# A change to a kernel

A Trainium2 kernel in raw Bass. Each change is traced through the code before it is run; then its result is given, and at the end why.

## The inputs

From the reference program:

~~~python
kernel_name = 'mk_decoder_preln_d2_seqx_r4_e7abf7'
~~~

The reference program's inputs, by name, type and shape:

~~~text
x: float32 [4, 512, 512]
ctx_1024: float32 [4, 512, 256]
L0_attn_in_proj_w: float32 [2048, 512]
L0_attn_conv_w: float32 [1024, 4]
L0_attn_conv_b: float32 [1024]
L0_attn_x_proj_w: float32 [160, 1024]
L0_attn_dt_ln_w: float32 [128]
L0_attn_B_ln_w: float32 [16]
L0_attn_C_ln_w: float32 [16]
L0_attn_dt_proj_w: float32 [1024, 128]
L0_attn_dt_bias: float32 [1024]
L0_attn_A_log: float32 [1024, 16]
L0_attn_D_skip: float32 [1024]
L0_attn_out_proj_w: float32 [512, 1024]
L0_xattn_Wq: float32 [512, 2048]
L0_xattn_Wk: float32 [256, 2048]
L0_xattn_Wv: float32 [256, 2048]
L0_xattn_Wo: float32 [2048, 512]
L0_xattn_gq: float32 [128]
L0_xattn_gk: float32 [128]
L0_ffn_gate_w: float32 [8, 512]
L0_ffn_W: float32 [512, 512]
L0_ffn_atoms: float32 [64, 4096]
L0_ffn_expert_atom_weights: float32 [8, 64]
L0_ffn_importance: float32 [8, 4096]
L0_ffn_mask_idx: int32 [4096]
L1_attn_Wq: float32 [512, 512]
L1_attn_Wk: float32 [512, 512]
L1_attn_Wv: float32 [512, 512]
L1_attn_Wo: float32 [512, 512]
L1_xattn_Wq: float32 [512, 512]
L1_xattn_bq: float32 [512]
L1_xattn_Wk: float32 [256, 512]
L1_xattn_bk: float32 [512]
L1_xattn_Wv: float32 [256, 512]
L1_xattn_bv: float32 [512]
L1_xattn_Wkv_dca: float32 [256, 1024]
L1_xattn_bkv_dca: float32 [1024]
L1_xattn_qn_w: float32 [32]
L1_xattn_qn_b: float32 [32]
L1_xattn_kn_w: float32 [32]
L1_xattn_kn_b: float32 [32]
L1_xattn_kn_dca_w: float32 [32]
L1_xattn_kn_dca_b: float32 [32]
L1_xattn_Wo: float32 [512, 512]
L1_xattn_bo: float32 [512]
L1_ffn_gate_w: float32 [12, 512]
L1_ffn_w1: float32 [12, 64, 512]
L1_ffn_w2: float32 [12, 512, 64]
L1_ffn_w3: float32 [12, 64, 512]
~~~

## The kernel

This version passes the check below. Parts that the changes do not touch are left out, as marked.

~~~python
import math
from contextlib import ExitStack, contextmanager
import numpy as np
import concourse.bass as bass
from concourse import mybir
F32 = mybir.dt.float32
BF16 = mybir.dt.bfloat16
I32 = mybir.dt.int32
U32 = mybir.dt.uint32
ALU = mybir.AluOpType
ACT = mybir.ActivationFunctionType
AX_X = mybir.AxisListType.X
ABSMAX = bass.bass_isa.ReduceOp.absmax
ds = bass.ds
P = 128
NB = 4
S = 512
H = 512
T = NB * S
# ... lines 20 to 24 left out
def section(nc, *names):
    with ExitStack() as ctx:
        sems = [ctx.enter_context(nc.semaphore(n, num=FIRST_SEM + k)) for k, n in enumerate(names)]
# ... lines 28 to 33 left out
    def after(self, ins):
        ins.then_inc(self.sem, 1)
        self.n += 1
        self.eng.wait_ge(self.sem, self.n)
# ... lines 38 to 43 left out
def rsqrt(dve, own, r, v, t, steps=3):
# ... lines 45 to 48 left out
        own.after(dve.scalar_tensor_tensor(out=t, in0=t, scalar=-0.5, in1=v, op0=ALU.mult, op1=ALU.mult))
        own.after(dve.scalar_tensor_tensor(out=r, in0=t, scalar=1.5, in1=r, op0=ALU.add, op1=ALU.mult))
def constants(nc, ident, identb):
    with section(nc, "const_pool", "const_dve") as (block, s_pool, s_dve):
        @block.gpsimd
        def _(pool):
            pool.memset(ident[:], 0.0).then_inc(s_pool, 1)
            pool.wait_ge(s_pool, 1)
            pool.affine_select(out=ident[:], in_=ident[:], compare_op=ALU.not_equal, fill=1.0, base=0,
                               pattern=[[-1, P]], channel_multiplier=1).then_inc(s_pool, 1)
# ... lines 59 to 62 left out
def norm_all(nc, tag, xa, xT, ident, quant=None, loads=(), rows=None, gate=None, keep=None):
    NT, R = NB * TT, 4
    RX = NT if rows is not None or keep is not None else R
    GR = 1 if quant is not None else 2
    by_act = [t for t in range(NT) if (t % 2 if GR == 1 else t < NT // 2)]
    with ExitStack() as ctx:
# ... lines 69 to 77 left out
        with section(nc, f"nm_lg_{tag}", f"nm_le_{tag}", f"nm_xn_{tag}", f"nm_tr_{tag}", f"nm_own_{tag}", f"nm_rs_{tag}", f"nm_ap_{tag}",
# ... lines 79 to 81 left out
            def _(sp):
# ... lines 83 to 86 left out
                if rows is not None:
                    for t in range(NT):
                        sp.wait_ge(s_xn, t + 1)
                        sp.dma_start(rows[t * P:(t + 1) * P, :], xn[:, t, :]).then_inc(s_row, 16)
                    sp.wait_ge(s_row, 16 * NT)
# ... lines 92 to 96 left out
            def _(dve):
# ... lines 98 to 101 left out
                def rounded(t):
# ... lines 103 to 105 left out
                    dve.tensor_scalar(v, v, MAGIC, MAGIC, ALU.add, ALU.subtract).then_inc(s_xn, 1)
# ... lines 107 to 183 left out
        self.xa, self.xT, self.xn, self.banks, self.ident, self.groups = xa, xT, xn, banks, ident, groups
# ... lines 185 to 188 left out
        self.ring = xn.shape[1]
# ... lines 190 to 219 left out
DIN, RK, NS, KW = 1024, 128, 16, 4
# ... lines 221 to 224 left out
PAD = 4
# ... lines 226 to 229 left out
ST = NSP // P
CELLS = H * H
def mamba(nc, A, x_dram, xa, u, gate, owq, dtq, zero, rmw, soft, sgd, bcd, kv, gqk, ident, identb):
    with ExitStack() as ctx:
        def sb(name, shape, dt, c=ctx):
            return c.enter_context(nc.sbuf_tensor(name, shape, dt))
# ... lines 236 to 265 left out
def entry(nc, A, x_dram, xa, xq, u, gate, owq, dtq, wq, cw, cb, dtb, dsk, a_neg, lnw, mx, mxa, winv, wsc, kk, rmw, zero, ident, identb):
    table, locu, tot = rmw[:3]
    rows = CELLS // 4
    zeros = spread(zero[:], rows // P * NE0 // S)
    NT, R = NB * TT, 4
# ... lines 271 to 278 left out
    with ExitStack() as ctx:
        def sb(name, shape, dt=F32):
            return ctx.enter_context(nc.sbuf_tensor(name, shape, dt))
# ... lines 282 to 307 left out
        with section(nc, *(f"en_w{c}" for c in range(HC)), *(f"en_x{b}" for b in range(NB)), "en_aw", "en_idx", "en_idxb",
# ... lines 309 to 340 left out
            def _(pool):
                pool.memset(zero[:], 0.0).then_inc(s_zero, 1)
                pool.iota(spare[:], pattern=[[0, 1]], base=CELLS, channel_multiplier=1,
                          allow_small_or_imprecise_dtypes=True).then_inc(s_sp, 1)
# ... lines 345 to 348 left out
                pool.affine_select(out=low, in_=eq[:], compare_op=ALU.is_gt, fill=0.0, base=0,
                                   pattern=[[0, ST], [-1, P]], channel_multiplier=1).then_inc(s_low, 1)
# ... lines 351 to 418 left out
            def _(dve):
                own = Order(dve, s_own)
                def quantized(i, n, r, w, out):
# ... lines 422 to 427 left out
                    dve.tensor_scalar(out, n, MAGIC, MAGIC, ALU.add, ALU.subtract).then_inc(s_done, 1)
# ... lines 429 to 469 left out
                dve.tensor_tensor(eq[:], along(idxf[:], P), idxb.rearrange("p (i q) -> p i q", q=P),
                                  ALU.is_equal).then_inc(s_eq, 1)
# ... lines 472 to 526 left out
def add_cells(pool, rmw, s_sum, lo, hi):
    table, locu, tot, old, new, s_gather, s_scatter = rmw
    for k in range(lo, hi):
        if k:
            pool.wait_ge(s_scatter, 16 * k)
        pool.indirect_dma_start(old[:, k % 2, :], None, table,
                                bass.IndirectOffsetOnAxis(ap=locu[:, k:k + 1], axis=0)).then_inc(s_gather, 16)
        pool.wait_ge(s_gather, 16 * (k + 1))
        pool.tensor_tensor(new[:, k % 2, :], old[:, k % 2, :], tot[:, k, :], ALU.add).then_inc(s_sum, 1)
        pool.wait_ge(s_sum, k - lo + 1)
        pool.indirect_dma_start(table, bass.IndirectOffsetOnAxis(ap=locu[:, k:k + 1], axis=0),
                                new[:, k % 2, :], None).then_inc(s_scatter, 16)
def in_proj_conv(nc, A, xa, xq, wq, hs, u, gate, owq, dtq, dwq, xwq, sgd, rmw, cw, cb, mx, mxa, winv, wsc, kk,
# ... lines 540 to 547 left out
    with ExitStack() as ctx:
# ... lines 549 to 559 left out
        with section(nc, "ip_mm", "ip_round", "ip_done", "cv_diag_s", "ip_own", "ip_scaled", "ip_silu", "ip_sg0", "ip_sg1",
# ... lines 561 to 575 left out
            def _(pe):
                for k, (what, i) in enumerate(steps):
# ... lines 578 to 584 left out
                    for b in range(NB):
# ... lines 586 to 590 left out
                        else:
                            first = i * P + (DIN if what == "gate" else 0)
# ... lines 593 to 632 left out
            def _(dve):
# ... lines 634 to 646 left out
                def quantized(i):
# ... lines 648 to 650 left out
                    dve.tensor_scalar(out, n, MAGIC, MAGIC, ALU.add, ALU.subtract).then_inc(s_q, 1)
# ... lines 652 to 667 left out
                for k, (what, i) in enumerate(steps):
# ... lines 669 to 675 left out
                    if what == "hs":
                        to, v = hs[:, i, :, PAD:PAD + S], v.rearrange("p (b s) -> p b s", b=NB)
                    else:
                        to = (gate if what == "gate" else u)[:, i, :]
                    own.after(dve.tensor_scalar(to, v, MAGIC, 127.0, ALU.subtract, ALU.min))
                    dve.tensor_scalar(to, to, -128.0, None, ALU.max).then_inc(s_d, 1)
# ... lines 682 to 685 left out
def x_proj(nc, u, xwq, bct, dtq, lnw, kk, bcd, rmw, identb):
    with ExitStack() as ctx:
        def sb(name, shape, dt):
            return ctx.enter_context(nc.sbuf_tensor(name, shape, dt))
# ... lines 690 to 698 left out
        parts = ((0, RK), (RK, NS), (RK + NS, NS))
        with section(nc, "xp_mm", "xp_cp", "xp_q", "xp_tr", "xp_te", "xp_be", "xp_own", "xp_st", "xp_sum") as (
# ... lines 701 to 705 left out
            def _(sp):
                for b in range(NB):
                    sp.wait_ge(s_be, b + 1)
                    sp.dma_start(bcd[:, b * S:(b + 1) * S], bct[:, b * S:(b + 1) * S]).then_inc(s_st, 16)
                sp.wait_ge(s_st, 16 * NB)
# ... lines 711 to 746 left out
            def _(dve):
                own = Order(dve, s_own)
                for b in range(NB):
# ... lines 750 to 770 left out
                    dve.tensor_scalar(q[:, b % 2], x, MAGIC, None, ALU.subtract).then_inc(s_q, 1)
# ... lines 772 to 781 left out
def softplus(nc, xa, u, dtq, dwq, dtb, kk, soft, bcd, rmw):
    with ExitStack() as ctx:
        def sb(name, shape, dt=F32):
            return ctx.enter_context(nc.sbuf_tensor(name, shape, dt))
# ... lines 786 to 791 left out
        with section(nc, "sf_mm", "sf_rnd", "sf_t", "sf_v", "sf_av", "sf_e", "sf_c", "sf_ln", "sf_dt", "sf_du", "sf_own",
# ... lines 793 to 801 left out
            def _(sp):
                for m in range(2 * NS):
                    sp.dma_start(bc[:, m, :], bcd[m, 0:S].partition_broadcast(P)).then_inc(s_bc, 16)
                for b in range(NB):
                    for i in range(PAIRS):
                        n, k = b * PAIRS + i, b * CT + 2 * i
                        sp.wait_ge(s_dt, n + 1)
                        sp.dma_start(dtd[k:k + 2].rearrange("k p s -> p k s"), two(v, b, i)).then_inc(s_st[b % 2], 16)
                        sp.wait_ge(s_du, n + 1)
                        sp.dma_start(dud[k:k + 2].rearrange("k p s -> p k s"), two(e, b, i)).then_inc(s_st[b % 2], 16)
# ... lines 812 to 827 left out
            def _(act):
                def rounded(b):
                    for i in range(PAIRS):
                        n = b * PAIRS + i
                        act.wait_ge(s_mm, n + 1)
                        if b >= 2 and i == 0:
                            act.wait_ge(s_st[b % 2], 32 * PAIRS * (b // 2))
# ... lines 835 to 857 left out
            def _(dve):
                own = Order(dve, s_own)
                def clamped(b):
                    for i in range(PAIRS):
# ... lines 862 to 864 left out
                        dve.tensor_scalar(x, x, MAGIC, S_DT, ALU.subtract, ALU.mult).then_inc(s_t, 1)
                clamped(0)
                for b in range(NB):
                    for i in range(PAIRS):
# ... lines 869 to 871 left out
                        dve.tensor_tensor(c, two(e, b, i), c, ALU.subtract).then_inc(s_c, 1)
# ... lines 873 to 883 left out
GS = 3
POOL_C = (1, 3, 5)
TILES = NB * CT
DT, SG = 3, 2
def scan(nc, A, xa, u, gate, dsk, a_neg, soft, sgd, bcd, kv, ssk, ident):
# ... lines 889 to 892 left out
    with ExitStack() as ctx:
        def sb(name, shape, dt=F32):
            return ctx.enter_context(nc.sbuf_tensor(name, shape, dt))
# ... lines 896 to 910 left out
        dA = ctx.enter_context(nc.psum_tensor("sc_dA", [P, 2, NG, S], F32))
# ... lines 912 to 922 left out
        with section(nc, "st_dA", "st_dBu", "st_h", "st_g", "st_y", "st_u", "st_yg", "st_yr", "st_yq", "st_gp",
# ... lines 924 to 935 left out
            def _(sp):
# ... lines 937 to 946 left out
                def rows(b, m):
# ... lines 948 to 952 left out
                    for first in (m * NG, NS + m * NG):
                        sp.dma_start(bc[:, first:first + NG, :],
                                     bcd[first:first + NG, b * S:(b + 1) * S].partition_broadcast(P)).then_inc(s_bc[m], 16)
# ... lines 956 to 1139 left out
            def _(dve):
# ... lines 1141 to 1146 left out
                for c in range(N):
# ... lines 1148 to 1153 left out
                    to = g[:, c % GS] if m in POOL_C else dA[:, c % 2]
# ... lines 1155 to 1173 left out
def out_proj(nc, A, x_dram, xa, yq, owq, kk, ssk, rkd, xT, gqk, ident):
    R, GROUPS = 4, (0, 8, 14, 16)
    with ExitStack() as ctx:
        def sb(name, shape, dt):
            return ctx.enter_context(nc.sbuf_tensor(name, shape, dt))
# ... lines 1179 to 1184 left out
        with section(nc, "op_mm", "op_out", "op_own", "op_rk_s", "op_rk_st", "op_g2", *(f"op_x{b}" for b in range(NB)),
                     "nm_rs_c0", "nm_xn_c0", "nm_tr_c0", "nm_cp_c0") as (
                block, s_mm, s_out, s_own, s_rk, s_rkst, s_g2, *sems):
# ... lines 1188 to 1200 left out
            def _(pe):
                for t in range(NB * TT):
                    if t >= 4:
                        pe.wait_ge(s_out, t - 3)
# ... lines 1205 to 1220 left out
            def _(dve):
# ... lines 1222 to 1230 left out
                for t in range(NB * TT):
# ... lines 1232 to 1234 left out
                    dve.scalar_tensor_tensor(out=xa[:, t, :], in0=ps[:, t % 4, :], scalar=kk[:, W_OUT:W_OUT + 1],
                                             in1=xa[:, t, :], op0=ALU.mult, op1=ALU.add).then_inc(s_out, 1)
                    dve.wait_ge(s_out, t + 1)
# ... lines 1238 to 1242 left out
        def sb(name, shape, dt=F32):
            return ctx.enter_context(nc.sbuf_tensor(name, shape, dt))
# ... lines 1245 to 1434 left out
XR, YR, GR = 4, 3, 8
# ... lines 1436 to 1444 left out
def experts0(nc, A, d, spare, rows, parts, xa, ident, held, raw_kv):
    NTT = NB * TT
    NA = 2 * NTT
    TL = 2 * T // P + NE0 - 1
    with ExitStack() as ctx:
        def sb(name, shape, dt=F32):
            return ctx.enter_context(nc.sbuf_tensor(name, shape, dt))
        s_x = [held.enter_context(nc.semaphore(f"e0_x{q}")) for q in range(XR)]
        s_g = [held.enter_context(nc.semaphore(f"e0_g{q}")) for q in range(GR)]
        gw = sb("e0_gw", [P, HC, NE0])
        lps = ctx.enter_context(nc.psum_tensor("e0_lps", [P, S], F32))
# ... lines 1456 to 1470 left out
        yt = sb("e0_yt", [P, YR, H])
        gy = sb("e0_gy", [P, GR, H])
# ... lines 1473 to 1499 left out
        number = sb("e0_number", [P, TL])
        ids = sb("e0_ids", [P, TL], U32)
        cum = ctx.enter_context(nc.psum_tensor("e0_cum", [P, 2, NA * NE0], F32))
        whole = ctx.enter_context(nc.psum_tensor("e0_lst", [P, S], F32))
# ... lines 1504 to 1511 left out
        with section(nc, "nm_rs_a1", "nm_xn_a1", "nm_tr_a1", "nm_cp_a1", "k1_mm", "k1_ev", "k1_c0", "k1_c1", "k1_st0", "k1_st1", "k1_st2", "e0_it", "e0_M", "e0_cum", "e0_df", "e0_e2", "e0_rw", "e0_tei", "e0_low", "e0_lst",
# ... lines 1513 to 1520 left out
            def _(sp):
# ... lines 1522 to 1524 left out
                def following(b):
                    sp.wait_ge(s_kmm, 2 * TT * (b - 1))
                    for to, src in context(b):
                        sp.dma_start(to, src).then_inc(s_c[b % 2], 16)
# ... lines 1529 to 1531 left out
                for i in range(TL):
                    sp.wait_ge(s_ye, i + 1)
                    sp.dma_start(parts[i * P:(i + 1) * P, :], yt[:, i % YR, :]).then_inc(s_st[i % YR], 16)
# ... lines 1535 to 1538 left out
                for q in range(YR):
                    sp.wait_ge(s_st[q], 16 * len(range(q, TL, YR)))
# ... lines 1541 to 1543 left out
            def _(pool):
                own = Order(pool, s_ownp)
                pool.iota(it[:], pattern=[[0, NTT], [1, NE0]], base=0, channel_multiplier=0,
                          allow_small_or_imprecise_dtypes=True)
                pool.iota(slot_f[:], pattern=[[1, P]], base=0, channel_multiplier=0,
                          allow_small_or_imprecise_dtypes=True)
                pool.iota(tile_f[:], pattern=[[1, TL]], base=0, channel_multiplier=0,
                          allow_small_or_imprecise_dtypes=True)
                pool.iota(token[:], pattern=[[0, 2], [P, NTT]], base=0, channel_multiplier=0,
                          allow_small_or_imprecise_dtypes=True)
# ... lines 1554 to 1558 left out
                pool.affine_select(out=tri[:], in_=tri[:], compare_op=ALU.is_ge, fill=-1.0, base=0, pattern=[[1, P]],
                                   channel_multiplier=-1).then_inc(s_it, 1)
# ... lines 1561 to 1567 left out
                pool.wait_ge(s_row, 1)
                for q in range(YR):
                    pool.wait_ge(s_st[q], 16 * len(range(q, TL, YR)))
                for n in range(NA):
                    j, k = divmod(n, 2)
                    if n >= GR:
                        pool.wait_ge(s_out, n - GR + 1)
# ... lines 1575 to 1668 left out
            def _(dve):
# ... lines 1670 to 1675 left out
                for j in range(NTT):
# ... lines 1677 to 1680 left out
                for k in range(2):
                    ins = dve.tensor_tensor(M[:, k * NTT:(k + 1) * NTT, :], it[:], along(tf[:, :, k], NE0), ALU.is_equal)
                ins.then_inc(s_M, 1)
                dve.tensor_tensor(rw[:, 0, :], top[:, :, 1], top[:, :, 0], ALU.subtract).then_inc(s_df, 1)
# ... lines 1685 to 1688 left out
                own.after(dve.tensor_scalar(exi[:], pre[:, :, NA - 1], float(P - 1), None, ALU.add))
# ... lines 1690 to 1692 left out
                own.after(dve.tensor_tensor(ex[:, 2, :], ex[:, 1, :], ex[:, 0, :], ALU.subtract))
                own.after(dve.tensor_scalar(ex[:, 3, :], ex[:, 2, :], float(P), -1.0, ALU.mult, ALU.add))
# ... lines 1695 to 1703 left out
                own.after(dve.tensor_tensor(high[:, :, 1, :], spread(tile_f[:], NA), along(dst[:, 2, :], TL), ALU.is_equal))
# ... lines 1705 to 1707 left out
                for q in range(4):
                    lo, hi = q * NA // 4, (q + 1) * NA // 4
                    dve.tensor_tensor(low[:, lo:hi, :], spread(slot_f[:], hi - lo), along(dst[:, 1, lo:hi], P),
                                      ALU.is_equal).then_inc(s_low, 1)
                own.after(dve.tensor_tensor(te[:], along(tile_f[:], NE0), spread(ex[:, 1, :], TL), ALU.is_ge))
                own.after(dve.tensor_reduce(tef[:], te[:], AX_X, ALU.add))
                own.after(dve.tensor_scalar(tef[:], tef[:], float(NE0 - 1), None, ALU.min))
                dve.tensor_copy(tei[:], tef[:]).then_inc(s_tei, 1)
                dve.wait_ge(s_lst, 1)
                own.after(dve.tensor_reduce(number[:], lst.rearrange("p k i -> p i k"), AX_X, ALU.add))
                dve.tensor_copy(ids[:], number[:]).then_inc(s_ids, 1)
                dve.tensor_copy(row_u[:], dst[:, 0, :]).then_inc(s_row, 1)
# ... lines 1720 to 1729 left out
                for i in range(TL):
# ... lines 1731 to 1733 left out
                    if i >= YR:
                        dve.wait_ge(s_st[i % YR], 16 * (i // YR))
                    dve.tensor_copy(yt[:, i % YR, :], yps[:, i % 2, :]).then_inc(s_ye, 1)
                for n in range(NA):
                    j, k = divmod(n, 2)
                    dve.wait_ge(s_g[n % GR], 16 * (n // GR + 1))
                    if k:
                        dve.wait_ge(s_out, n)
                    dve.scalar_tensor_tensor(out=xa[:, j, :], in0=gy[:, n % GR, :], scalar=rw[:, 2 + k, j:j + 1],
                                             in1=xa[:, j, :], op0=ALU.mult, op1=ALU.add).then_inc(s_out, 1)
                    if k:
                        dve.wait_ge(s_out, n + 1)
# ... lines 1746 to 1749 left out
def attn1(nc, A, xa, d, spare, ident, raw_kv, kn, vn, kst, wqc):
    with ExitStack() as ctx:
        def sb(name, shape, dt=F32):
            return ctx.enter_context(nc.sbuf_tensor(name, shape, dt))
# ... lines 1754 to 1773 left out
        with section(nc, "a1_w", "k1_b", "k1_kd", "k1_vd", "k1_ss", "k1_own", *(f"k1_kl{q}" for q in range(3)), *(f"k1_vl{q}" for q in range(3)),
# ... lines 1775 to 1778 left out
            s_mG, s_G, s_tr, s_low, s_mU, s_U, s_mS, s_bias, s_exp, s_wr, s_mZ, s_Z, s_mV, s_V, s_mY, s_ye, s_own = sems[12:]
            @block.sync
            def _(sp):
# ... lines 1782 to 1794 left out
                for i, (to, src) in enumerate(loads):
                    sp.dma_start(to, src).then_inc(s_w if i < HC else s_b, 16)
# ... lines 1797 to 1811 left out
            def _(pool):
                own = Order(pool, s_kown)
                pool.wait_ge(s_b, 16 * (len(loads) - HC))
                parts = ksq[:].rearrange("p (h d) -> p h d", d=HD)
                def summed(x, to):
                    n = HD // 2
                    while n:
                        out = parts[:, :, 0:n] if n > 1 else to
                        own.after(pool.tensor_tensor(out, x[:, :, 0:n], x[:, :, n:2 * n], ALU.add))
                        x, n = parts, n // 2
                for t in range(KV + HC + 1):
# ... lines 1823 to 1832 left out
                    if t >= KV:
                        pool.tensor_tensor(heads, heads, along(mean[:], HD), ALU.subtract).then_inc(s_kd, 1)
                        pool.wait_ge(s_kd, t + 1)
                        continue
                    own.after(pool.tensor_tensor(heads, heads, along(mean[:], HD), ALU.subtract))
                    pool.tensor_tensor(ksq[:], kb[:, q, :], kb[:, q, :], ALU.mult).then_inc(s_kd, 1)
                    pool.wait_ge(s_kd, t + 1)
                    summed(parts, kst[:, 0, t * NH1:(t + 1) * NH1].unsqueeze(2))
# ... lines 1841 to 1909 left out
            def _(dve):
                own = Order(dve, s_own)
# ... lines 1912 to 1958 left out
        def sb(name, shape, dt=F32, c=ctx):
            return c.enter_context(nc.sbuf_tensor(name, shape, dt))
# ... lines 1961 to 1979 left out
def qkv1(nc, A, wq, bq, bo, wo, aff, xT, kr, kn, vn, kst, kT, v, xa, ident, ctx):
# ... lines 1981 to 1985 left out
    with section(nc, "q1_mm", "q1_ev", "q1_sq", "q1_nrm", "q1_kn", "q1_T", "q1_te", "q1_own", "q1_v", "q1_kl0",
                 "q1_kl1") as (block, s_mm, s_ev, s_sq, s_nrm, s_kn, s_T, s_te, s_own, s_v, s_kl0, s_kl1):
# ... lines 1988 to 2053 left out
        def _(dve):
            own = Order(dve, s_own)
# ... lines 2056 to 2080 left out
def heads1(nc, qT, kT, v, wo, xa, ident, ctx):
# ... lines 2082 to 2108 left out
    with section(nc, "h1_S", "h1_bias", "h1_exp", "h1_rl", "h1_pd", "h1_T", "h1_ea", "h1_O", "h1_Oe", "h1_Y", "h1_ye",
                 "h1_own") as (block, s_S, s_bias, s_exp, s_rl, s_pd, s_T, s_ea, s_O, s_Oe, s_Y, s_ye, s_own):
        @block.tensor
        def _(pe):
            def scores(s):
# ... lines 2114 to 2116 left out
                for i, h in enumerate(heads):
                    rows = slice(h * HD, (h + 1) * HD)
                    ins = pe.matmul(ps[:, 2 * (s % 2) + i, :], qT[rows, g, b * S + j * P:b * S + (j + 1) * P],
                                    kT[rows, b, g, :], start=True, stop=True)
# ... lines 2121 to 2200 left out
        def _(dve):
            own = Order(dve, s_own)
# ... lines 2203 to 2206 left out
            for s in range(N + 2):
                if s < N:
# ... lines 2209 to 2212 left out
                    dve.tensor_tensor(dc[:, q], score(s, MAIN, S), along(sm[:, q, 0, 1, :], DCA), ALU.subtract)
# ... lines 2214 to 2227 left out
                    added(*finished(s - 2), YB)
            for j in range(TT):
                added(NB - 1, j, YB - j % 2 * 4)
NE1, FE, SLOTS = 12, 64, 2
CAP = math.ceil(T / NE1 * 1.25)
# ... lines 2233 to 2240 stand in the diff
    with ExitStack() as ctx:
        def sb(name, shape, dt=F32):
            return ctx.enter_context(nc.sbuf_tensor(name, shape, dt))
        s_x = [held.enter_context(nc.semaphore(f"e1_x{q}")) for q in range(XR1)]
        tokens = out.rearrange("b s c -> (b s) c")
        tiles = out.rearrange("b (j p) c -> p (b j) c", p=P)
        gw = sb("e1_gw", [P, HC, NE1])
        w13 = sb("e1_w13", [P, HC, NE1, 2 * FE])
        w2 = sb("e1_w2", [FE, NE1, H])
        lps = ctx.enter_context(nc.psum_tensor("e1_lps", [P, S], F32))
        with ExitStack() as c2:
            xT = c2.enter_context(nc.sbuf_tensor("e1_xT", [P, HC, T], F32))
            norm_all(nc, "e1", xa, xT, ident, loads=[(w13[:], A["e1_w13"]), (w2[:], A["e1_w2"])],
                     rows=rows, gate=(gw, A["e1_gwT"].rearrange("(c p) e -> p c e", p=P), lps))
        xs = sb("e1_xs", [P, XR1, H])
        xsT = sb("e1_xsT", [P, 2, 2, 2, ROOM])
        bs = sb("e1_bs", [FE, 2, ROOM])
        ab = sb("e1_ab", [FE, 2, ROOM])
        hT = sb("e1_hT", [FE, 2, ROOM])
        yt = sb("e1_yt", [P, YR1, H])
        lg = sb("e1_lg", [P, NTT, NE1])
        ex = sb("e1_ex", [P, NTT, NE1])
        sm = sb("e1_sm", [P, 4, NTT])
        w = sb("e1_w", [P, SLOTS, NTT])
        top = sb("e1_top", [P, NTT, 8])
        ti = sb("e1_ti", [P, NTT, 8], U32)
        tf = sb("e1_tf", [P, NTT, 8])
        it = sb("e1_it", [P, NTT, NE1])
        M = sb("e1_M", [P, NA, NE1])
        tot = sb("e1_tot", [P, NE1, NA])
        pre = sb("e1_pre", [P, NE1, NA])
        keep = sb("e1_keep", [P, NE1, NA])
        pos = sb("e1_pos", [P, NA, NE1])
# ... lines 2274 to 2276 left out
        slot_f = sb("e1_slot_f", [P, HALF])
        token = sb("e1_token", [P, SLOTS, NTT])
        lane = sb("e1_lane", [P, 1])
        dst = sb("e1_dst", [P, 7, SLOTS, NTT])
        pieces = sb("e1_pieces", [P, 3, NA], BF16)
# ... lines 2282 to 2287 stand in the diff
        high = sb("e1_high", [P, NA, 2, TL], BF16)
        pairs = sb("e1_pairs", [P, NA, TL], BF16)
        number = sb("e1_number", [P, TL])
        ids = sb("e1_ids", [P, TL], U32)
        ps = ctx.enter_context(nc.psum_tensor("e1_ps", [P, 7, S], F32))
        cum = ps[:, 5:7, 0:NA * NE1]
        lst = ps[:, 4, 0:2 * TL]
        wls = ps[:, 6, 0:3 * TL]
        def turned_ps(e):
            return ps[:, 2 * (e % 2):2 * (e % 2) + 2, 0:2 * ROOM].rearrange("p a (c t) -> p a c t", c=2)
# ... lines 2298 to 2311 stand in the diff
                pool.iota(it[:], pattern=[[0, NTT], [1, NE1]], base=0, channel_multiplier=0,
                          allow_small_or_imprecise_dtypes=True)
                pool.iota(slot_f[:], pattern=[[1, HALF]], base=0, channel_multiplier=0,
                          allow_small_or_imprecise_dtypes=True)
                pool.iota(tile_f[:], pattern=[[1, TL]], base=0, channel_multiplier=0,
                          allow_small_or_imprecise_dtypes=True)
# ... lines 2318 to 2323 stand in the diff
                pool.memset(keep[:, :, 0:1], 0.0)
                pool.affine_select(out=tri[:], in_=tri[:], compare_op=ALU.is_ge, fill=-1.0, base=0, pattern=[[1, P]],
                                   channel_multiplier=-1).then_inc(s_it, 1)
                pool.wait_ge(s_ids, 1)
                def taken(t):
                    if t >= XR1:
                        pool.wait_ge(s_xT, t - XR1 + 1)
                    pool.indirect_dma_start(xs[:, t % XR1, :], None, rows,
                                            bass.IndirectOffsetOnAxis(ap=ids[:, t:t + 1], axis=0)
                                            ).then_inc(s_x[t % XR1], 16)
# ... lines 2334 to 2341 stand in the diff
                for e in range(NE1):
                    for t in range(2 * e + XR1, 2 * e + XR1 + 2):
                        if t < TL:
                            taken(t)
                    if e:
# ... lines 2347 to 2352 stand in the diff
                pe.wait_ge(s_it, 1)
                pe.wait_ge(s_M, 1)
                pe.matmul(cum[:, 0, :], ones[:], M[:].rearrange("p a e -> p (a e)"), start=True, stop=True)
                pe.matmul(cum[:, 1, :], tri[:], M[:].rearrange("p a e -> p (a e)"), start=True, stop=True).then_inc(s_cum, 1)
                for a in range(NA):
# ... lines 2358 to 2361 left out
                def turned(e):
                    if e >= 2:
                        pe.wait_ge(s_xe, e - 1)
                    for h in range(2):
                        t = 2 * e + h
                        pe.wait_ge(s_x[t % XR1], 16 * (t // XR1 + 1))
                        for c in range(HC):
                            ins = pe.transpose(turned_ps(e)[:, c // 2, c % 2, h * HALF:(h + 1) * HALF],
                                               xs[:, t % XR1, c * P:(c + 1) * P], ident[:])
# ... lines 2371 to 2379 left out
                def outputs(e):
                    pe.wait_ge(s_hT, e + 1)
                    for h in range(2):
                        if e:
                            pe.wait_ge(s_ya if h else s_yd, e)
                        pe.matmul(ps[:, 5 + h, :], hT[:, e % 2, h * HALF:(h + 1) * HALF], w2[:, e, :], start=True,
# ... lines 2386 to 2394 left out
                for e in range(NE1 + 1):
                    if e + 1 < NE1:
                        turned(e + 1)
                    if e < NE1:
# ... lines 2399 to 2402 left out
            def _(act):
                act.wait_ge(s_cen, 1)
                act.activation(ex[:], lg[:], ACT.Exp).then_inc(s_ex, 1)
                for e in range(NE1 + 1):
                    if e < NE1:
# ... lines 2408 to 2412 left out
                        if e >= 2:
                            act.wait_ge(s_y, 2 * (e - 1))
                        act.activation(hT[:, e % 2, :], ab[:, e % 2, :], ACT.Silu).then_inc(s_hT, 1)
                    if e:
                        t = 2 * (e - 1) + 1
# ... lines 2418 to 2423 stand in the diff
            @block.vector
            def _(dve):
                own = Order(dve, s_own)
                own.after(dve.tensor_copy(lg[:].rearrange("p j e -> p (j e)"), lps[:, 0:NTT * NE1]))
                own.after(dve.tensor_reduce(sm[:, 0, :], lg[:], AX_X, ALU.max))
                dve.tensor_tensor(lg[:], lg[:], along(sm[:, 0, :], NE1), ALU.subtract).then_inc(s_cen, 1)
# ... lines 2430 to 2432 left out
                own.after(dve.tensor_tensor(ex[:], ex[:], along(sm[:, 2, :], NE1), ALU.mult))
                for j in range(NTT):
                    ins = dve.max(top[:, j, :], ex[:, j, :])
                own.after(ins)
                for j in range(NTT):
# ... lines 2438 to 2441 left out
                for k in range(SLOTS):
                    ins = dve.tensor_tensor(M[:, k * NTT:(k + 1) * NTT, :], it[:], along(tf[:, :, k], NE1), ALU.is_equal)
# ... lines 2444 to 2446 left out
                own.after(dve.tensor_tensor(w[:], top[:, :, 0:SLOTS].rearrange("p j k -> p k j"),
                                            spread(sm[:, 3, :], SLOTS), ALU.mult))
                dve.wait_ge(s_cum, 1)
                own.after(dve.tensor_copy(tot[:], cum[:, 0, :].rearrange("p (a e) -> p e a", e=NE1)))
                own.after(dve.tensor_tensor_scan(pre[:].rearrange("p e a -> p (e a)"), keep[:].rearrange("p e a -> p (e a)"),
                                                 tot[:].rearrange("p e a -> p (e a)"), 0.0, ALU.mult, ALU.add))
                own.after(dve.tensor_tensor(pos[:], cum[:, 1, :].rearrange("p (a e) -> p a e", e=NE1),
                                            pre[:].rearrange("p e a -> p a e"), ALU.add))
                own.after(dve.tensor_tensor(pos[:], pos[:], M[:], ALU.mult))
                rank, over, half, first, hi, lo, expert = (dst[:, i] for i in range(7))
                own.after(dve.tensor_reduce(rank.rearrange("p k j -> p (k j)"), pos[:], AX_X, ALU.add))
                dve.tensor_copy(expert, tf[:, :, 0:SLOTS].rearrange("p j k -> p k j"))
                dve.tensor_scalar(over, rank, float(CAP), None, ALU.is_gt)
                dve.tensor_scalar(first, rank, -1.0, None, ALU.add)
                own.after(dve.tensor_scalar(half, rank, float(HALF), None, ALU.is_gt))
                dve.scalar_tensor_tensor(out=hi, in0=expert, scalar=2.0, in1=half, op0=ALU.mult, op1=ALU.add)
                own.after(dve.scalar_tensor_tensor(out=lo, in0=half, scalar=-float(HALF), in1=first, op0=ALU.mult,
                                                   op1=ALU.add))
                own.after(dve.scalar_tensor_tensor(out=lo, in0=over, scalar=2.0 * T, in1=lo, op0=ALU.mult, op1=ALU.add))
                hi, lo, group = (x.rearrange("p k j -> p (k j)") for x in (hi, lo, token[:]))
                own.after(dve.tensor_tensor(pairs[:], spread(tile_f[:], NA), along(hi, TL), ALU.is_equal))
                dve.tensor_tensor(high[:, :, 0, :], pairs[:], along(group, TL), ALU.mult)
                own.after(dve.tensor_scalar(high[:, :, 1, :], pairs[:], lane[:], None, ALU.mult))
                for q in range(4):
# ... lines 2471 to 2482 stand in the diff
                own.after(dve.tensor_copy(pieces[:, 1], rest[:, 0]))
                own.after(dve.tensor_tensor(rest[:, 1], rest[:, 0], pieces[:, 1], ALU.subtract))
                own.after(dve.tensor_copy(pieces[:, 2], rest[:, 1]))
                for i in range(3):
                    ins = dve.tensor_tensor(part[:, :, i, :], pairs[:], along(pieces[:, i], TL), ALU.mult)
# ... lines 2488 to 2497 left out
                for e in range(NE1 + 1):
                    if e + 1 < NE1:
                        turned(e + 1)
                    if e < NE1:
                        dve.wait_ge(s_bs, e + 1)
                        if e >= 2:
                            dve.wait_ge(s_hT, e - 1)
                        dve.tensor_tensor(ab[:, e % 2, :], hidden_ps(e)[0:FE, :], bs[:, e % 2, :], ALU.mult).then_inc(s_ab, 1)
                    if e:
                        t = 2 * (e - 1)
# ... lines 2508 to 2514 stand in the diff
    rows = nc.dram_tensor("token_rows", (T, H), F32, kind="Internal").ap()
    soft = tuple(nc.dram_tensor(n, (NB * CT, P, S), F32, kind="Internal").ap() for n in ("scan_dt", "scan_dtu"))
    keys = nc.dram_tensor("cross_keys", (XH * NB, P, S), F32, kind="Internal").ap()
    values = nc.dram_tensor("cross_values", (XH * NB, P, TT, XD), F32, kind="Internal").ap()
    rkd = nc.dram_tensor("cross_rk", (XH * NB, S), F32, kind="Internal").ap()
    sgd = nc.dram_tensor("scan_gate", (CT, P, T), F32, kind="Internal").ap()
    bcd = nc.dram_tensor("scan_bc", (2 * NS, T), BF16, kind="Internal").ap()
# ... lines 2522 to 2525 left out
    parts = nc.dram_tensor("expert_rows", ((2 * T // P + NE0 - 1) * P, H), F32, kind="Internal").ap()
    with ExitStack() as ctx:
        ident = ctx.enter_context(nc.sbuf_tensor("ident", [P, P], F32))
        identb = ctx.enter_context(nc.sbuf_tensor("identb", [P, P], BF16))
        constants(nc, ident, identb)
        locu = ctx.enter_context(nc.sbuf_tensor("locu", [P, ST], U32))
# ... lines 2532 to 2538 left out
        xa = ctx.enter_context(nc.sbuf_tensor("xa", [P, NB * TT, H], F32))
        with ExitStack() as c1:
            u = c1.enter_context(nc.sbuf_tensor("u", [P, CT, T], BF16))
            gqk = c1.enter_context(nc.sbuf_tensor("c0_gqk", [P, 1], F32))
            spare = first_columns(u)
            with ExitStack() as c2:
                gate = c2.enter_context(nc.sbuf_tensor("gate", [P, CT, T], BF16))
                owq = c2.enter_context(nc.sbuf_tensor("owq", [P, CT, H], BF16))
                dtq = c2.enter_context(nc.sbuf_tensor("dtq", [P, T], BF16))
                zero = c2.enter_context(nc.sbuf_tensor("zero", [P, S], F32))
                mamba(nc, A, x_dram, xa, u, gate, owq, dtq, zero, rmw, soft, sgd, bcd, (keys, values, rkd), gqk, ident,
                      identb)
            d = c1.enter_context(nc.sbuf_tensor("e0_d", [P, HC, NE0, H], F32))
            cross0(nc, A, xa, spare, gqk, ident, table, d, keys, values, rkd)
            experts0(nc, A, d, spare, rows, parts, xa, ident, ctx, raw_kv)
# ... lines 2554 to 2560 stand in the diff
    d = {"x": i["x"]}
    for n in ("in_proj_w", "x_proj_w", "dt_proj_w", "out_proj_w"):
        d[n + "T"] = c(i["L0_attn_" + n].T)
    for n in ("conv_b", "dt_bias", "D_skip"):
        d[n] = c(i["L0_attn_" + n].reshape(CT, P).T)
# ... lines 2566 to 2568 left out
    d["gqk"] = np.stack([i["L0_xattn_gq"], i["L0_xattn_gk"]], axis=1)
    d["ctxT"] = c(i["ctx_1024"].reshape(T, CC).T)
    d["c0_wq"] = c(i["L0_xattn_Wq"].reshape(HC, P, XH, XD).transpose(2, 1, 0, 3))
    kv = np.stack([i["L0_xattn_Wk"].reshape(KC, P, XH, XD), i["L0_xattn_Wv"].reshape(KC, P, XH, XD)], axis=3)
# ... lines 2573 to 2576 left out
    d["importanceT"] = c(i["L0_ffn_importance"].T)
    d["mask_idx"] = i["L0_ffn_mask_idx"]
    d["mask_idxT"] = c(i["L0_ffn_mask_idx"].reshape(ST, P).T)
    d["e0_gwT"] = c(i["L0_ffn_gate_w"].T)
    d["e0_wT"] = c(i["L0_ffn_W"].T)
    for n in ("q", "k", "o"):
        d["a1_w" + n] = i["L1_attn_W" + n]
    d["a1_wvT"] = c(i["L1_attn_Wv"].T)
# ... lines 2585 to 2587 left out
    k, v = apart(np.concatenate([i["L1_xattn_Wk"], i["L1_xattn_Wv"]], axis=-1))
    kd, vd = i["L1_xattn_Wkv_dca"][:, :H], i["L1_xattn_Wkv_dca"][:, H:]
    d["c1_wkv"] = c(np.stack([k, v, kd, vd]).reshape(4, KC, P, H).transpose(2, 0, 1, 3))
    last = d["ctxT"].reshape(KC, P, NB, S)[:, :, :, S - P:].transpose(2, 1, 0, 3)
# ... lines 2592 to 2598 left out
    d["c1_aff"] = c(np.stack([np.tile(i["L1_xattn_" + n], HG) for n in ("qn_w", "qn_b", "kn_w", "kn_b", "kn_dca_w",
                                                                        "kn_dca_b")], axis=1))
    d["e1_gwT"] = c(i["L1_ffn_gate_w"].T)
    w13 = np.concatenate([i["L1_ffn_w1"], i["L1_ffn_w3"]], axis=1)
    d["e1_w13"] = c(w13.reshape(NE1, 2 * FE, HC, P).transpose(3, 2, 0, 1))
    d["e1_w2"] = c(i["L1_ffn_w2"].transpose(2, 0, 1))
    return d
def kernel(**inputs):
# ... lines 2607 to 2609 left out
    arrays, A = {}, {}
    for name, a in _laid_out(inputs).items():
        arrays[f"in_{name}_dram"] = a
        A[name] = nc.dram_tensor(f"in_{name}_dram", a.shape, mybir.dt.from_np(a.dtype), kind="ExternalInput").ap()
    out = nc.dram_tensor("out_0_dram", (NB, S, H), F32, kind="ExternalOutput").ap()
# ... lines 2615 to 2617 left out
~~~

## The check

Each version is built for the chip and then run in the instruction-level simulator with its race detector on. The run must end, and the outputs must be finite and agree with the reference within bounds. A version can fail by a data race, a semaphore race, a deadlock, NaN or inf, wrong values, a read of memory that it has not written, or a refusal by the build. The simulator fills memory that was never written with NaN and refuses most reads of bytes that still belong to an earlier tile.

## Change 1, to the kernel above

~~~diff
--- before.py
+++ after.py
@@ -2233,8 +2233,8 @@
 HALF = P
 ROOM = 2 * HALF
 NTT = NB * TT
-XR1, YR1 = 6, 4
-def experts1(nc, A, rows, xa, out, ident, held):
+XR1, YR1 = 6, 8
+def experts1(nc, A, rows, parts, xa, out, ident, held):
     NA = SLOTS * NTT
     TL = 2 * NE1
     assert CAP <= ROOM
@@ -2282,6 +2282,11 @@
         rest = sb("e1_rest", [P, 2, NA])
         part = sb("e1_part", [P, NA, 3, TL], BF16)
         wl = sb("e1_wl", [P, TL])
+        spill = sb("e1_spill", [P, 1])
+        own_row = sb("e1_own_row", [P, SLOTS])
+        own_u = sb("e1_own_u", [P, SLOTS], U32)
+        own_w = sb("e1_own_w", [P, SLOTS])
+        gy = sb("e1_gy", [P, SLOTS, H])
         unused = sb("e1_unused", [P, TL])
         to = sb("e1_to", [P, TL], U32)
         low = sb("e1_low", [P, NA, HALF], BF16)
@@ -2298,14 +2303,21 @@
         def hidden_ps(e):
             return lps[:, 0:ROOM] if e % 2 else ps[:, 4, 0:ROOM]
         with section(nc, "e1_it", "e1_cen", "e1_exs", "e1_M", "e1_cum", "e1_low", "e1_lst", "e1_ids", "e1_part", "e1_wls", "e1_wl", "e1_xT", "e1_xe",
-                     "e1_h", "e1_bs", "e1_ab", "e1_hT", "e1_y", "e1_ya", "e1_yd", "e1_sum", "e1_out", "e1_own", "e1_ownp") as (
+                     "e1_h", "e1_bs", "e1_ab", "e1_hT", "e1_y", "e1_ya", "e1_yd", "e1_sum", "e1_out", "e1_row", "e1_get",
+                     "e1_cmb", "e1_own", "e1_ownp", *(f"e1_st{q}" for q in range(YR1))) as (
                 block, s_it, s_cen, s_ex, s_M, s_cum, s_low, s_lst, s_ids, s_part, s_wls, s_wl, s_xT, s_xe, s_h, s_bs, s_ab, s_hT, s_y, s_ya,
-                s_yd, s_sum, s_out, s_own, s_ownp):
+                s_yd, s_sum, s_out, s_row, s_get, s_cmb, s_own, s_ownp, *s_st):
             @block.sync
             def _(sp):
                 for j in range(NTT):
                     sp.dma_start(tiles[:, j, :], xa[:, j, :]).then_inc(s_out, 16)
-                sp.wait_ge(s_out, 16 * NTT)
+                for t in range(TL):
+                    sp.wait_ge(s_ya if t % 2 else s_yd, t // 2 + 1)
+                    sp.dma_start(parts[t * HALF:(t + 1) * HALF, :], yt[:, t % YR1, :]).then_inc(s_st[t % YR1], 16)
+                sp.wait_ge(s_sum, 32 * NE1)
+                sp.wait_ge(s_cmb, SLOTS)
+                sp.dma_start(tiles[:, NTT - 1, :], xa[:, NTT - 1, :]).then_inc(s_out, 16)
+                sp.wait_ge(s_out, 16 * (NTT + 1))
             @block.gpsimd
             def _(pool):
                 own = Order(pool, s_ownp)
@@ -2318,6 +2330,8 @@
                 pool.iota(token[:], pattern=[[0, SLOTS], [P, NTT]], base=0, channel_multiplier=0,
                           allow_small_or_imprecise_dtypes=True)
                 pool.iota(lane[:], pattern=[[0, 1]], base=1, channel_multiplier=1, allow_small_or_imprecise_dtypes=True)
+                pool.iota(spill[:], pattern=[[0, 1]], base=T - P + 1, channel_multiplier=1,
+                          allow_small_or_imprecise_dtypes=True)
                 pool.memset(ones[:], 1.0)
                 pool.memset(tri[:], 0.0)
                 own.after(pool.memset(keep[:], 1.0))
@@ -2334,8 +2348,7 @@
                 def given(t):
                     pool.wait_ge(s_ya if t % 2 else s_yd, t // 2 + 1)
                     pool.indirect_dma_start(tokens, bass.IndirectOffsetOnAxis(ap=to[:, t:t + 1], axis=0),
-                                            yt[:, t % YR1, :], None, bounds_check=T - 1, oob_is_err=False,
-                                            compute_op=ALU.add).then_inc(s_sum, 16)
+                                            yt[:, t % YR1, :], None, compute_op=ALU.add).then_inc(s_sum, 16)
                 for t in range(XR1):
                     taken(t)
                 pool.wait_ge(s_out, 16 * NTT)
@@ -2347,6 +2360,12 @@
                         pool.wait_ge(s_sum, 32 * e)
                     for t in (2 * e, 2 * e + 1):
                         given(t)
+                pool.wait_ge(s_row, 1)
+                for q in range(YR1):
+                    pool.wait_ge(s_st[q], 16 * len(range(q, TL, YR1)))
+                for k in range(SLOTS):
+                    pool.indirect_dma_start(gy[:, k, :], None, parts,
+                                            bass.IndirectOffsetOnAxis(ap=own_u[:, k:k + 1], axis=0)).then_inc(s_get, 16)
                 pool.wait_ge(s_sum, 32 * NE1)
             @block.tensor
             def _(pe):
@@ -2418,6 +2437,7 @@
                         act.wait_ge(s_y, t + 1)
                         if t >= YR1:
                             act.wait_ge(s_sum, 32 * ((t - YR1) // 2 + 1))
+                            act.wait_ge(s_st[t % YR1], 16 * (t // YR1))
                         if e == 1:
                             act.wait_ge(s_wl, 1)
                         act.activation(yt[:, t % YR1, :], ps[:, 6, :], ACT.Copy, scale=wl[:, t:t + 1]).then_inc(s_ya, 1)
@@ -2471,12 +2491,17 @@
                     a, z = q * NA // 4, (q + 1) * NA // 4
                     dve.tensor_tensor(low[:, a:z, :], spread(slot_f[:], z - a), along(lo[:, a:z], HALF),
                                       ALU.is_equal).then_inc(s_low, 1)
+                dve.scalar_tensor_tensor(out=own_row[:], in0=expert[:, :, NTT - 1], scalar=float(ROOM),
+                                         in1=first[:, :, NTT - 1], op0=ALU.mult, op1=ALU.add)
+                own.after(dve.tensor_scalar(own_w[:], over[:, :, NTT - 1], -1.0, 1.0, ALU.mult, ALU.add))
+                own.after(dve.tensor_tensor(own_row[:], own_row[:], own_w[:], ALU.mult))
+                dve.tensor_copy(own_u[:], own_row[:]).then_inc(s_row, 1)
                 dve.wait_ge(s_lst, 1)
                 own.after(dve.tensor_reduce(number[:], lst.rearrange("p (k i) -> p i k", k=2), AX_X, ALU.add))
-                dve.tensor_scalar(unused[:], number[:], 0.0, float(T), ALU.is_equal, ALU.mult)
+                dve.tensor_scalar(unused[:], number[:], 0.0, spill[:], ALU.is_equal, ALU.mult)
                 own.after(dve.tensor_scalar(number[:], number[:], 1.0, None, ALU.subtract))
                 dve.tensor_scalar(ids[:], number[:], 0.0, None, ALU.max).then_inc(s_ids, 1)
-                dve.scalar_tensor_tensor(out=to[:], in0=unused[:], scalar=1.0 + 1.0 / T, in1=number[:], op0=ALU.mult, op1=ALU.add)
+                dve.tensor_tensor(to[:], unused[:], number[:], ALU.add)
                 whole = w[:].rearrange("p k j -> p (k j)")
                 own.after(dve.tensor_copy(pieces[:, 0], whole))
                 own.after(dve.tensor_tensor(rest[:, 0], whole, pieces[:, 0], ALU.subtract))
@@ -2508,7 +2533,15 @@
                         dve.wait_ge(s_y, t + 1)
                         if t >= YR1:
                             dve.wait_ge(s_sum, 32 * ((t - YR1) // 2 + 1))
+                            dve.wait_ge(s_st[t % YR1], 16 * (t // YR1))
                         dve.tensor_scalar(yt[:, t % YR1, :], ps[:, 5, :], wl[:, t:t + 1], None, ALU.mult).then_inc(s_yd, 1)
+                dve.wait_ge(s_out, 16 * NTT)
+                dve.wait_ge(s_get, 16 * SLOTS)
+                for k in range(SLOTS):
+                    if k:
+                        dve.wait_ge(s_cmb, k)
+                    dve.scalar_tensor_tensor(out=xa[:, NTT - 1, :], in0=gy[:, k, :], scalar=own_w[:, k:k + 1],
+                                             in1=xa[:, NTT - 1, :], op0=ALU.mult, op1=ALU.add).then_inc(s_cmb, 1)
 def program(nc, A, out):
     x_dram = A["x"].rearrange("b (j p) c -> p (b j) c", p=P)
     table = nc.dram_tensor("sparse_table", (CELLS + P, NE0), F32, kind="Internal").ap()
@@ -2554,7 +2587,7 @@
             kst = c1.enter_context(nc.sbuf_tensor("k1_st", [P, 3, NB * TT * NH1], F32))
             attn1(nc, A, xa, d, spare, ident, raw_kv, kn, vn, kst, wqc)
             cross1(nc, A, xa, d, spare, ident, kn, vn, kst, wqc)
-        experts1(nc, A, rows, xa, out, ident, ctx)
+        experts1(nc, A, rows, parts, xa, out, ident, ctx)
 def _laid_out(inputs):
     i = {k: np.asarray(v) for k, v in inputs.items()}
     c = np.ascontiguousarray
~~~

### Trace

1. The diff by hunk.
 - `YR1` goes 4→8, and `experts1` gains `parts`.
 - New SBUF: `spill`, `own_row`, `own_u`, `own_w`, `gy`. `yt` doubles.
 - New semaphores: `s_row`, `s_get`, `s_cmb`, `s_st[0..7]`.
 - SP copies 24 tiles of `yt` to `parts`, then rewrites output tile 15.
 - Pool adds the iota of `spill`, drops the bounds check in `given`, and gathers twice into `gy`.
 - ACT and DVE add a wait on `s_st` before reusing `yt`.
 - DVE computes `own_row`, `own_w`, `own_u`, changes `unused` and `to`, and adds a two-step combine into `xa[:, 15, :]`.
 - The call site passes `parts`.

2. Names and semaphores. The list holds 22 names through `e1_out`, then three new ones, two Order semaphores and eight `e1_st`, 35 in all. The unpacking has the same order and ends in `*s_st`. `FIRST_SEM` is left out. No collision is visible.

3. Space. `yt` grows by 4·2048 = 8192 B and `gy` takes 4096 B per partition. `xT` (32 KiB) has been released before `xs` is allocated. `w13` and `w2` are 24576 B each, `xa` is 32768 B, `yt` is now 16384 B, `xs` 12288 B, `xsT` 8192 B, `low` 8192 B. With the smaller tensors this is around 160 KiB. The left-out outer tensors prevent an exact total, but the visible part is far below 208 KiB.

4. Target of an unused slot. `number` is 0 there. `unused` = `spill` = 2048−128+1+p = 1921+p, and `number` becomes −1, so `to` = 1920+p. This is in range for every lane, so dropping `bounds_check=T - 1` gives no access out of bounds. For a used slot `unused` is 0 and `to` is the token. `tensor_scalar` with an immediate and a `[P, 1]` fp32 pointer is legal on VectorE. The U32 output is an exact small integer.

5. Who writes `spill` first? Pool does, before the `affine_select` that increments `s_it`. It sits beside `lane`, which DVE also reads. PE waits on `s_it` before producing `cum`, and DVE waits `s_cum` and later `s_lst` before reading `spill`. Closed by `pe.wait_ge(s_it, 1)`.

6. Can a real token's row be hit by an unused slot? Yes: rows 1920..2047. `CAP` = ceil(213.33) = 214, so lanes 86..127 of every odd tile are unused and name rows 2006..2047. A real token of those rows in the same DMA is a repeated index. The Trainium skill's DMA page says one writer's data survives, with exactly one addend. The added value is zero (`wl` is 0, and `ids` is clamped to row 0, so the product is finite), but a real addend may be lost. Rows below 1920 are untouched by this.

7. Is the loss repaired? SP finally writes `tiles[:, NTT - 1, :]`, precisely rows 1920..2047, from `xa[:, 15, :]`. It first waits `s_sum` ≥ 32·12 = 384, so all 24 adds have landed. Whatever the adds left there is overwritten.

8. Value of the rewritten tile. `own_row` = expert·256 + rank−1. Tile t = 2e+half holds `parts` rows t·128 + slot, so for e=3, rank 140: 768+139 = 907 = 7·128+11, and `lo` = 139−128 = 11. It matches. When over capacity, `own_w` = 0 makes the row 0 and the weight 0, and row 0 is written and finite. `yt` already carries `wl`, so weight 1 is right. `expert` and `first` are not rebound by `hi, lo, group = ...`. The maximum row is 11·256+213 = 3029, and `parts` has at least 32·128 rows.

9. DVE order. `expert` and `first` precede `own.after(... half ...)`. `own_row` is written, then `own_w` with its wait. VectorE is strict FIFO and the semaphore belongs to the later instruction, so both are done before the product. The product has its own wait before `own_u`. The `s_row` increment is on the copy itself, and Pool waits for it.

10. Ring of `yt`. For t=0..7 there is no reuse. For t=8 DVE waits `s_sum` ≥ 32 and `s_st[0]` ≥ 16. For t=16, `s_sum` ≥ 160 and `s_st[0]` ≥ 32. For t=23 ACT waits `s_sum` ≥ 256 and `s_st[7]` ≥ 32. DMA t+8 on a given `s_st` cannot be issued before tile t+8 is written, and that follows the wait for DMA t. So no two DMAs share an `s_st` in flight. Pool's final wait is 16·3 = 48 for each q, and the counts agree.

11. Deadlock? SP's copies need only `s_ya`/`s_yd`. Pool's `given` needs the same and `s_out` ≥ 256. DVE at t=8 and ACT at t=9 need pair 0 added, which of the tiles needs 0 and 1 only. The final chain is Pool gathers → DVE combine → SP write, with no edge back. No cycle.

12. `xa[:, 15, :]`: the first output DMA reads it, and DVE waits `s_out` ≥ 256 before writing. Combine k=1 waits `s_cmb` ≥ 1, and SP waits `s_cmb` ≥ 2. The 17th `s_out` increment can only follow DVE's wait, and Pool's `s_out` wait precedes all of `s_sum`. `s_get` is awaited only at its full 32.

13. `parts` was last gathered in `experts0`, where DVE waits every `s_g` before using `gy`. So the old reads have landed before SP writes. The new gathers wait for all `s_st`.

14. Two adds in flight. Within expert e, `given(2e)` and `given(2e+1)` have no wait between them. Before, one expert's two tiles held distinct tokens and unused slots were dropped. Now, if an expert has under 128 tokens, or a token of rows 2006..2047 stands in its first tile, both DMAs may touch one row. The skill says nothing orders them and an addend can be lost. By step 7 those rows are overwritten, so values survive. Is it a reported race? That depends on gate data and on whether the detector compares resolved rows. The passing kernel already has these two accumulates unordered on the same `tokens` pattern, so a detector working on the declared pattern treats them the same before and after. Only row-level tracking makes a difference. This stays open.

15. Weighing. Values, counts, ring reuse, bounds and first writes all close. The riskiest new access is the zero add into rows 1920..2047. Its value effect is closed by `sp.wait_ge(s_sum, 32 * NE1)` before the last output DMA. The remaining danger is a data race between the two adds of one expert, possible but not certain. The forecast is a pass, with that race as the main alternative.

Verdict before the run: it passes the check (chance of passing: 62 in 100).

### Result

The version failed with a data race.

~~~text
RaceCondition: Single-core race (core 0)
READ(out_0_dram) without proper synchronization with prior op WRITE(out_0_dram) that updates e1_sum to 16, but this READ only waited on e1_sum >= 0 since its last clear or decrement (1130 increments before that are not counted). Both are SDMA packets (numbered per (queue, engine) ring, over the whole run, in the order their producers registered them): prior is packet #143 on SWDGE queue 0 (qPoolDynamic) engine 12; current is packet #144 on SWDGE queue 0 (qPoolDynamic) engine 8: different SDMA engines of one queue, and nothing but a waited semaphore orders packets across engines. Remedy: wait t [cut]
Prior Instruction I-28705 :  PL DMACopy out=[dt.float32@out_0_dram_set:[[512, 2048], [1, 512]]] in=[dt.float32@e1_yt_set:[[4096, 128], [1, 512]], dt.uint32@e1_to_set:[[24, 128], [1, 1]], R[Pool_last_index_28703]] queue=qPoolDynamic mode=Copy oob_is_err=True cce_op=AluOpType.add single_packet=False ant_dge_precooked=False  update:S[e1_sum]+=16
Current Instruction I-28709 :  PL DMACopy out=[dt.float32@out_0_dram_set:[[512, 2048], [1, 512]]] in=[dt.float32@e1_yt_set+512:[[4096, 128], [1, 512]], dt.uint32@e1_to_set+1:[[24, 128], [1, 1]], R[Pool_last_index_28707]] queue=qPoolDynamic mode=Copy oob_is_err=True cce_op=AluOpType.add single_packet=False ant_dge_precooked=False  update:S[e1_sum]+=16
~~~

## Trying a fix

Step 14 found it: I-28705 and I-28709 are `given(0)` and `given(1)`, on engines 12 and 8 with `e1_sum` waited only to 0; the remedy is cut. Repair: a wait between an expert's adds, and, for step 6's repeats, lane-own rows for last-tile tokens.

~~~diff
--- before.py
+++ after.py
@@ -2284,4 +2284,5 @@
         wl = sb("e1_wl", [P, TL])
         spill = sb("e1_spill", [P, 1])
+        kept = sb("e1_kept", [P, TL])
         own_row = sb("e1_own_row", [P, SLOTS])
         own_u = sb("e1_own_u", [P, SLOTS], U32)
@@ -2360,4 +2361,6 @@
                         pool.wait_ge(s_sum, 32 * e)
                     for t in (2 * e, 2 * e + 1):
+                        if t % 2:
+                            pool.wait_ge(s_sum, 16 * t)
                         given(t)
                 pool.wait_ge(s_row, 1)
@@ -2499,8 +2502,11 @@
                 dve.wait_ge(s_lst, 1)
                 own.after(dve.tensor_reduce(number[:], lst.rearrange("p (k i) -> p i k", k=2), AX_X, ALU.add))
-                dve.tensor_scalar(unused[:], number[:], 0.0, spill[:], ALU.is_equal, ALU.mult)
+                own.after(dve.scalar_tensor_tensor(out=kept[:], in0=number[:], scalar=float(T - P), in1=number[:],
+                                                   op0=ALU.is_gt, op1=ALU.mult))
+                own.after(dve.tensor_tensor(kept[:], number[:], kept[:], ALU.subtract))
+                dve.tensor_scalar(unused[:], kept[:], 0.0, spill[:], ALU.is_equal, ALU.mult)
                 own.after(dve.tensor_scalar(number[:], number[:], 1.0, None, ALU.subtract))
                 dve.tensor_scalar(ids[:], number[:], 0.0, None, ALU.max).then_inc(s_ids, 1)
-                dve.tensor_tensor(to[:], unused[:], number[:], ALU.add)
+                dve.scalar_tensor_tensor(out=to[:], in0=unused[:], scalar=-1.0, in1=kept[:], op0=ALU.add, op1=ALU.add)
                 whole = w[:].rearrange("p k j -> p (k j)")
                 own.after(dve.tensor_copy(pieces[:, 0], whole))
~~~

Each odd tile waits for `16 * t`, each later even tile for `32 * e`, so every add follows the previous one's landing. Numbers above 1920 become 0 in `kept`, so `to` is either a distinct row below 1920 or 1920 plus the lane: no row repeats within one DMA. The last tile is rewritten from `parts`. `kept` takes 96 bytes. The awaited adds precede tiles that need them, so no cycle appears. A fault hidden in the new gathers or combine remains the main risk. Chance of passing: 85 in 100.

The patched version passed the check.

The pass bears out the missing order; the patched version was not run on a chip. The patch cures the fault and gives up the overlap of an expert's two adds. Separate spill rows for even and odd tiles would keep it only if the real tokens of both spill tiles were redirected too, at the price of rewriting a second output tile. The `kept` rows were not tested without the wait, so neither hunk is proven alone.

## Why change 1 failed

An accumulate reads its destination and writes it later, so adds in flight together need disjoint rows, or an order such as a semaphore wait between them; the Trainium skill's DMA page gives the rule. Before, an unused slot got −1 + 2048·(1+1/2048) = 2048, which `bounds_check=T - 1, oob_is_err=False` dropped, and an expert's real tokens are distinct. By the code the final output on a chip would be unharmed (not run), since SP rewrites rows 1920..2047.

The trace in hindsight. Step 14 reached the place and then excused it: "The passing kernel already has these two accumulates unordered on the same `tokens` pattern". It left open whether the detector judges the declared pattern or the resolved rows. The same pattern passed before, so the declared pattern alone was not flagged, and the resolved rows had to decide.

The new target 1920+p is identical in columns 0 and 1. One unused lane in the second tile plus its row's token in the first suffices, and so does a lane unused in both tiles. Step 14's rows 2006..2047 are too narrow: an expert with 128+k tokens leaves lanes k..127 of its second tile unused, so any first-tile token from row 1920+k up collides. Step 14 should have been ranked as the failure.

Step 7 is right that the values are repaired, but a later overwrite does not order the two adds; step 15 let it outweigh the race. Step 6's repeated index inside one DMA was a hazard of its own, harmless to the values after the overwrite, and no run reported it. The patched version does not have it: there a last-tile token also goes to its lane's row.

To carry over. When a change redirects dropped scatter slots of an accumulating DMA to real rows, list the resolved rows of each DMA, where none may repeat, and of every pair of DMAs in flight together. A later overwrite of those rows protects the values but does not order the adds.
